# Startup reordered across the engines, and the field-row DMAs moved from the SP queue to the Activation queue

A Trainium2 kernel in raw Bass, reviewed for correctness before it was run.

## The reference

~~~python
import numpy as np
import jax
import jax.numpy as jnp
def _softmax(x, axis=-1):
    return jax.nn.softmax(x, axis=axis)
def _gelu(x):
    return jax.nn.gelu(x, approximate=True)
def _silu(x):
    return jax.nn.silu(x)
def _sigmoid(x):
    return jax.nn.sigmoid(x)
def _layernorm(x, axis=-1, eps=1e-05):
    m = jnp.mean(x, axis=axis, keepdims=True)
    v = jnp.var(x, axis=axis, keepdims=True)
    return (x - m) / jnp.sqrt(v + eps)
def _scatter_add(tgt, idx, src, axis=0):
    return tgt.at[idx].add(src)
def _segment_sum(src, seg, n):
    return jax.ops.segment_sum(src, seg, n)
kernel_name = 'mk_rec_standalone_d1_rec_r8_ae1014'
def setup_inputs(seed: int=0):
    np.random.seed(seed)
    _w = jnp.asarray
    def _rec_inputs():
        import jax
        import jax.numpy as jnp
        _rk = jax.random.key(seed)
        r_x0 = -0.000520686 + 1.00062 * jax.random.normal(jax.random.fold_in(_rk, 1), (2048, 32, 32), jnp.float32)
        return r_x0
    r_x0 = _rec_inputs()
    def _L0_rec_setup():
        import jax, jax.numpy as jnp
        import numpy as np
        B, M, D = (256, 32, 32)
        H1, H2 = (128, 64)
        def _cin_layer(x0, x, kernel):
            m = x0.shape[1]
            h_prev = x.shape[1]
            W = kernel.reshape(m, h_prev, kernel.shape[1])
            return jnp.einsum('bmd,bhd,mho->bod', x0, x, W)
        key = jax.random.key(seed)
        ks = jax.random.split(key, 5)
        x0 = jax.random.normal(ks[0], (B, M, D), dtype=jnp.float32)
        k1 = jax.random.normal(ks[1], (M * M, M), dtype=jnp.float32) * 0.05
        k2 = jax.random.normal(ks[2], (M * M, H1), dtype=jnp.float32) * 0.05
        k3 = jax.random.normal(ks[3], (M * H1, H2), dtype=jnp.float32) * 0.05
        kf = jax.random.normal(ks[4], (M + H1 + H2, 1), dtype=jnp.float32) * 0.05
        return {'x0': x0, 'k1': k1, 'k2': k2, 'k3': k3, 'kf': kf}
    _L0_rec_all = _L0_rec_setup()
    _L0_rec_in = {k: v for k, v in _L0_rec_all.items() if k in ('k1', 'k2', 'k3', 'kf')}
    del _L0_rec_all
    return {'r_x0': r_x0, 'L0_rec_k1': _L0_rec_in['k1'], 'L0_rec_k2': _L0_rec_in['k2'], 'L0_rec_k3': _L0_rec_in['k3'], 'L0_rec_kf': _L0_rec_in['kf']}
def reference(r_x0, L0_rec_k1, L0_rec_k2, L0_rec_k3, L0_rec_kf):
    import jax
    import jax.numpy as jnp
    def _L0_rec_ref(x0, k1, k2, k3, kf):
        import jax, jax.numpy as jnp
        import numpy as np
        B, M, D = (256, 32, 32)
        H1, H2 = (128, 64)
        def _cin_layer(x0, x, kernel):
            m = x0.shape[1]
            h_prev = x.shape[1]
            W = kernel.reshape(m, h_prev, kernel.shape[1])
            return jnp.einsum('bmd,bhd,mho->bod', x0, x, W)
        x = x0
        finals = []
        for k in (k1, k2, k3):
            x = _cin_layer(x0, x, k)
            finals.append(jnp.sum(x, axis=-1))
        finals = jnp.concatenate(finals, axis=-1)
        logit = finals @ kf
        return logit
    y = _L0_rec_ref(r_x0, L0_rec_k1, L0_rec_k2, L0_rec_k3, L0_rec_kf)
    return y
_drawn_inputs = setup_inputs
def setup_inputs(seed=0):
    import zlib
    import numpy as np
    out = dict(_drawn_inputs(seed))
    spreads = {}
    factors = {}
    for name, (base, spread) in spreads.items():
        noise = np.random.default_rng([zlib.crc32(name.encode()), seed]).standard_normal(out[name].shape)
        drawn = base * np.exp(spread * noise) if base else spread * noise
        out[name] = jnp.asarray(drawn.astype(out[name].dtype))
    for name, factor in factors.items():
        out[name] = (out[name] * factor).astype(out[name].dtype)
    return out
~~~

## The kernel before

This version passed the check below.

~~~python
from contextlib import ExitStack
import numpy as np
import concourse.bass as bass
from concourse import mybir
F32 = mybir.dt.float32
BF16 = mybir.dt.bfloat16
ALU = mybir.AluOpType
ACT = mybir.ActivationFunctionType
AX = mybir.AxisListType
B, M, D = 2048, 32, 32
H1, H2 = 128, 64
G = M
Q = 4
P = Q * M
CHUNK = 512
CHUNKS = 4
SLAB = CHUNKS * CHUNK
SLABS = B * D // SLAB
PAIR = SLAB // 2
BCH = CHUNK // D
WRAP = 2 * M
NBUF = 4
ZERO, A, B_, C = (0, 0), (9, 2), (6, 6), (7, 8)
UV, UW, VW, WW = range(4)
TILES = 4
FIRST = {UV: (ZERO, A), UW: (ZERO, B_), VW: (A, C), WW: (B_, C)}
SECOND = {UW: (ZERO, C), VW: (A, B_)}
HALFWAY = slice((Q - 1) * M, P)
def index(pair, q, i):
    return tuple((i + first + step * q) % M for first, step in pair)
def rows_of_tables():
    orders = [[index(FIRST[t], q, i) for q in range(Q) for i in range(M)] for t in range(TILES)]
    rows = [[a * M + c for a, c in o] for o in orders] + [[c * M + a for a, c in o] for o in orders]
    return np.array(rows + [[(p % M) * (M + 1) for p in range(P)]])
def selections():
    pick = np.zeros((M, Q, M), np.float32)
    fold = np.zeros((Q, M, M), np.float32)
    home, fix = {}, np.zeros((P, 2, 2, P), np.float32)
    for q in range(Q):
        for i in range(M):
            for m in index((B_, C), q, i):
                pick[m, q, i] += 1
                fold[q, i, m] += 1
            for n, t in enumerate((UV, WW)):
                home[frozenset(index(FIRST[t], q, i))] = (n, q * M + i)
    for source, t in enumerate((UW, VW)):
        for q in range(Q):
            for i in range(M):
                n, row = home[frozenset(index(SECOND[t], q, i))]
                fix[q * M + i, n, source, row] += 1
    return (np.tile(pick.reshape(M, P), (CHUNKS, 1)),
            np.concatenate([fix.reshape(P, 4 * P), fold.reshape(P, M)], axis=1))
def wait(engine, semaphore, value):
    if not isinstance(value, int) or value > 0:
        engine.wait_ge(semaphore, value)
def cin_kernel(nc, u_rows, v_rows, x_chunks, k1g, k2t, k3f, kf, pick, fixes, out, t_tab):
    with ExitStack() as ctx:
        def sb(name, shape, dt=F32):
            return ctx.enter_context(nc.sbuf_tensor(name, shape, dt))
        def pb(name, shape):
            return ctx.enter_context(nc.psum_tensor(name, shape, F32))
        def sem(name):
            return ctx.enter_context(nc.semaphore(name))
        us = [sb(f"u_{n}", [P, SLAB]) for n in range(NBUF)]
        vs = [sb(f"v_{n}", [P, SLAB]) for n in range(NBUF)]
        xc = [sb(f"xc_{n}", [P, CHUNK]) for n in range(NBUF)]
        feat = [sb(f"feat_{p}", [P, SLAB]) for p in range(2)]
        prod = [sb(f"prod_{p}", [P, TILES, SLAB]) for p in range(2)]
        ysb = [sb(f"ysb_{p}", [P, CHUNK]) for p in range(2)]
        xy = [sb(f"xy_{p}", [P, CHUNK]) for p in range(2)]
        k3s = prod[1][:, 0:2, :].rearrange("h t n -> h (t n)")[:, 0:(M + 1) * H2].rearrange("h (m o) -> h m o", o=H2)
        k3kf = prod[1][:, 2, :].rearrange("h (m o) -> h m o", o=H2)
        k2s = prod[1][:, 3, 0:M * G]
        idle = sb("idle", [P, CHUNK], BF16)
        vk = sb("vk", [H1, M + 1])
        ts = sb("ts", [M + 1, M * G])
        k1s = sb("k1s", [P, 2 * TILES + 1, G])
        tl = sb("tl", [P, TILES, G])
        tr = sb("tr", [P, TILES, G])
        td = sb("td", [M, G])
        w = sb("w", [P, TILES, 2 * G])
        wf = sb("wf", [P, G])
        kf1 = sb("kf1", [P, 1])
        picks = sb("picks", [P, P])
        fixs = sb("fixs", [P, 4 * P + M])
        ones = sb("ones", [P, CHUNKS])
        sums = sb("sums", [P, SLABS * BCH])
        result = sb("result", [CHUNKS, SLABS * BCH])
        acc = [[pb(f"acc_{p}_{h}", [P, CHUNK]) for h in range(2)] for p in range(2)]
        rot = pb("rot", [P, SLAB])
        t_ps = [acc[0][1][2 * M * n:2 * M * n + M + 1, :] for n in range(2)]
        fixes_ps = [acc[1][h][:, 0:2 * G].rearrange("p (n g) -> p n g", g=G) for h in range(2)]
        fold_ps = [acc[1][0][2 * M:3 * M, 2 * G:3 * G], acc[1][1][0:M, 2 * G:3 * G]]
        k2_in, kf2_in, kf1_in = (sem(n) for n in ("k2_in", "kf2_in", "kf1_in"))
        k3_in = [sem(f"k3_in{half}") for half in range(2)]
        pick_in, fix_in, k1_in = sem("pick_in"), sem("fix_in"), sem("k1_in")
        first_in = [sem(f"first_in{half}") for half in range(2)]
        uv_in = [sem(f"uv_in{n}") for n in range(NBUF)]
        xc_in = [sem(f"xc_in{n}") for n in range(NBUF)]
        feat_in = [sem(f"feat_in{p}") for p in range(2)]
        t_out, t_first_in, t_vw_in, t_last_in, t_ww_in, td_in, lin_in = (
            sem(n) for n in ("t_out", "t_first_in", "t_vw_in", "t_last_in", "t_ww_in", "td_in", "lin_in"))
        stored = sem("stored")
        cleared, idle_ready, ones_ready = sem("cleared"), sem("idle_ready"), sem("ones_ready")
        k3kf_ready, k3kf_last, v_ready = sem("k3kf_ready"), sem("k3kf_last"), sem("v_ready")
        t_ready, ts_ready = sem("t_ready"), sem("ts_ready")
        w_ready = [sem(f"w_ready{h}") for h in range(2)]
        fix_ready = [sem(f"fix_ready{h}") for h in range(2)]
        fixed = [sem(f"fixed{h}") for h in range(2)]
        fold_ready = [sem(f"fold_ready{h}") for h in range(2)]
        wf_ready = [sem(f"wf_ready{h}") for h in range(2)]
        rot_ready = sem("rot_ready")
        uv_ready = sem("uv_ready")
        squares_ready = sem("squares_ready")
        products_ready = sem("products_ready")
        feat_ready = sem("feat_ready")
        acc_ready = sem("acc_ready")
        y_ready = sem("y_ready")
        xy_ready = sem("xy_ready")
        sums_ready = sem("sums_ready")
        logits_ready, result_ready = sem("logits_ready"), [sem(f"result_ready{n}") for n in range(2)]
        block = ctx.enter_context(nc.Block())
        def rows_of(x, s, rows, columns, first=0, width=None):
            return bass.AP(tensor=x.tensor, offset=s * (P * columns) + first,
                           ap=[[columns, rows], [1, width or columns]])
        def table(left, right):
            (a, da), (c, dc) = left, right
            return bass.AP(tensor=t_tab.tensor, offset=(a * WRAP + c) * G,
                           ap=[[(da * WRAP + dc) * G, Q], [(WRAP + 1) * G, M], [1, G]])
        def pair(n):
            return slice(n * PAIR, (n + 1) * PAIR)
        def chunk(c):
            return slice(c * CHUNK, (c + 1) * CHUNK)
        def quad(c):
            return slice(c * M, (c + 1) * M)
        whole = t_tab.rearrange("p m g -> p (m g)")
        K3_HALVES = [slice(0, 1 + M // 2), slice(1 + M // 2, 1 + M)]
        POOL_V = slice(3 * M // 4, M)
        LOGIT_PARTS = [(0, SLABS - 1), (SLABS - 1, SLABS)]
        @block.sync
        def _(sp):
            def load_xc(s, n):
                sp.dma_start(xc[n][:], rows_of(x_chunks, s, P, CHUNK)).then_inc(xc_in[n], 16)
            def load(s, n):
                sp.dma_start(us[n][:], rows_of(u_rows, s, P, SLAB)).then_inc(uv_in[n], 16)
                sp.dma_start(vs[n][:], rows_of(v_rows, s, P, SLAB)).then_inc(uv_in[n], 16)
            def place_fields(s, p):
                fields = rows_of(u_rows, s, M, SLAB)
                sp.wait_ge(feat_ready, s + 1)
                sp.dma_start(feat[p][quad(1), :], fields).then_inc(feat_in[p], 16)
            for half in range(2):
                sp.dma_start(k3s[:, K3_HALVES[half], :], k3f[:, K3_HALVES[half], :]).then_inc(k3_in[half], 16)
            sp.dma_start(k2s, k2t).then_inc(k2_in, 16)
            load_xc(0, 0)
            for half in (1, 0):
                for r, x in ((us, u_rows), (vs, v_rows)):
                    sp.dma_start(r[0][:, pair(half)], rows_of(x, 0, P, SLAB, half * PAIR, PAIR)
                                 ).then_inc(first_in[half], 16)
            load_xc(1, 1)
            sp.wait_ge(ts_ready, 2)
            for copy in range(2):
                sp.dma_start(whole[copy * M:(copy + 1) * M, :].rearrange("p (copy n) -> p copy n", copy=2),
                             ts[0:M, :].rearrange("p (one n) -> p one n", one=1).to_broadcast([M, 2, M * G])
                             ).then_inc(t_out, 16)
            sp.dma_start(us[1][:], rows_of(u_rows, 1, P, SLAB)).then_inc(uv_in[1], 16)
            sp.wait_ge(t_out, 32)
            sp.dma_start(tl[:, UW, :], table(*FIRST[UW])).then_inc(t_first_in, 16)
            sp.dma_start(tr[:, UW, :], table(*FIRST[UW][::-1])).then_inc(t_first_in, 16)
            sp.dma_start(tl[:, WW, :], table(*FIRST[WW])).then_inc(t_last_in, 16)
            sp.dma_start(vs[1][:], rows_of(v_rows, 1, P, SLAB)).then_inc(uv_in[1], 16)
            place_fields(0, 0)
            for s in range(2, NBUF):
                load_xc(s, s)
                load(s, s)
            def fetch(s, n, more=True):
                if not isinstance(s, int) or s > NBUF:
                    place_fields(s - NBUF, n % 2)
                if more:
                    sp.wait_ge(rot_ready, s - NBUF + 1)
                    load_xc(s, n)
                    read = 4 * (s - NBUF + 1)
                    sp.wait_ge(uv_ready, read)
                    sp.wait_ge(products_ready, read)
                    load(s, n)
            for n in range(NBUF):
                fetch(NBUF + n, n)
            with sp.Fori(2, SLABS // NBUF) as it:
                for n in range(NBUF):
                    fetch(NBUF * it + n, n)
            for n in range(NBUF):
                fetch(SLABS + n, n, more=False)
            for n, (s0, s1) in enumerate(LOGIT_PARTS):
                sp.wait_ge(result_ready[n], 1)
                sp.dma_start(bass.AP(tensor=out.tensor, offset=s0 * CHUNKS * BCH,
                                     ap=[[BCH, CHUNKS], [CHUNKS * BCH, s1 - s0], [1, BCH]]),
                             result[:, s0 * BCH:s1 * BCH].rearrange("c (s n) -> c s n", n=BCH)).then_inc(stored, 16)
            sp.wait_ge(stored, 32)
        @block.scalar
        def _(act):
            def square_w(s, p, n):
                nc.scalar.activation(prod[p][:, WW, pair(n)], rot[:, pair(n)], ACT.Square).then_inc(squares_ready, 1)
            def square_fields(s, p, n):
                wait(act, acc_ready, s - 1)
                if p == 0:
                    wait(act, feat_in[0], 0)
                nc.scalar.activation(feat[p][:], us[n][:], ACT.Square).then_inc(feat_ready, 1)
            def take_y(s, p):
                act.wait_ge(acc_ready, s + 1)
                wait(act, xy_ready, s - 1)
                nc.scalar.activation(ysb[p][:], acc[p][1][:], ACT.Identity, bias=kf1[:]).then_inc(y_ready, 1)
            act.dma_start(vk[:, M:M + 1], kf[M:M + H1, :]).then_inc(kf2_in, 16)
            act.dma_start(kf1[:], bass.AP(tensor=kf.tensor, offset=0, ap=[[0, CHUNKS], [1, M], [1, 1]])
                          ).then_inc(kf1_in, 16)
            act.wait_ge(k3_in[0], 16)
            act.dma_start(picks[:], pick).then_inc(pick_in, 16)
            act.dma_start(k1s[:], k1g).then_inc(k1_in, 16)
            act.dma_start(fixs[:], fixes).then_inc(fix_in, 16)
            act.wait_ge(rot_ready, 1)
            square_w(0, 0, 0)
            act.wait_ge(t_ready, 1)
            nc.scalar.copy(ts[:, CHUNK:], t_ps[1]).then_inc(ts_ready, 1)
            act.wait_ge(ts_ready, 2)
            act.wait_ge(cleared, 1)
            act.dma_start(wf[quad(1), :], ts[M:M + 1, :]).then_inc(lin_in, 16)
            for half in range(2):
                act.wait_ge(first_in[half], 32)
            act.wait_ge(products_ready, 2)
            square_w(0, 0, 1)
            act.wait_ge(t_out, 32)
            act.dma_start(tl[:, VW, :], table(*FIRST[VW])).then_inc(t_first_in, 16)
            act.dma_start(tl[:, UV, :], table(*FIRST[UV])).then_inc(t_last_in, 16)
            act.dma_start(tr[:, UV, :], table(*FIRST[UV][::-1])).then_inc(t_last_in, 16)
            square_fields(0, 0, 0)
            act.wait_ge(kf1_in, 16)
            def step(it, n):
                s = NBUF * it + n
                p, q = n % 2, (n + 1) % 2
                if not isinstance(s, int) or s >= 1:
                    take_y(s - 1, q)
                if not isinstance(s, int) or s + 1 < SLABS:
                    act.wait_ge(rot_ready, s + 2)
                    wait(act, acc_ready, s)
                    square_w(s + 1, q, 0)
                    m, turn = (n + 1) % NBUF, it + (n + 1) // NBUF
                    wait(act, uv_in[m], 32 * turn + (32 if m else 0))
                    square_fields(s + 1, q, m)
                    act.wait_ge(products_ready, 4 * (s + 1) + 2)
                    square_w(s + 1, q, 1)
            for n in range(NBUF):
                step(0, n)
            with act.Fori(1, SLABS // NBUF - 1) as it:
                for n in range(NBUF):
                    step(it, n)
            for n in range(NBUF):
                step(SLABS // NBUF - 1, n)
            take_y(SLABS - 1, (SLABS - 1) % 2)
            s0, s1 = LOGIT_PARTS[0]
            act.wait_ge(logits_ready, 1)
            nc.scalar.copy(result[:, s0 * BCH:s1 * BCH], rot[0:CHUNKS, s0 * BCH:s1 * BCH]).then_inc(result_ready[0], 1)
        @block.gpsimd
        def _(pool):
            pool.wait_ge(k3_in[0], 16)
            pool.wait_ge(k3_in[1], 16)
            nc.gpsimd.tensor_tensor(k3kf[:, POOL_V, :], k3s[:, 1 + POOL_V.start:1 + M, :],
                                    k3s[:, 0:1, :].to_broadcast([H1, M // 4, H2]), ALU.mult).then_inc(k3kf_last, 1)
            def multiply_uv(p, n, half):
                nc.gpsimd.tensor_tensor(prod[p][:, UV, pair(half)], us[n][:, pair(half)], vs[n][:, pair(half)],
                                        ALU.mult).then_inc(uv_ready, 2)
            for half in (1, 0):
                pool.wait_ge(first_in[half], 32)
                multiply_uv(0, 0, half)
            pool.wait_ge(t_out, 32)
            pool.dma_start(tr[:, VW, :], table(*FIRST[VW][::-1])).then_inc(t_vw_in, 16)
            pool.dma_start(tr[:, WW, :], table(*FIRST[WW][::-1])).then_inc(t_ww_in, 16)
            pool.dma_start(td[:], bass.AP(tensor=t_tab.tensor, offset=0,
                                          ap=[[(WRAP + 1) * G, M], [1, G]])).then_inc(td_in, 16)
            pool.wait_ge(wf_ready[1], 1)
            def step(it, n):
                s = NBUF * it + n
                if isinstance(s, int) and s + 1 == SLABS:
                    return
                m, turn = (n + 1) % NBUF, it + (n + 1) // NBUF
                wait(pool, uv_in[m], 32 * turn + (32 if m else 0))
                wait(pool, acc_ready, s)
                for half in range(2):
                    multiply_uv((n + 1) % 2, m, half)
            for n in range(NBUF):
                step(0, n)
            with pool.Fori(1, SLABS // NBUF - 1) as it:
                for n in range(NBUF):
                    step(it, n)
            for n in range(NBUF):
                step(SLABS // NBUF - 1, n)
        @block.vector
        def _(dve):
            nc.vector.memset(idle[:], 0.0).then_inc(idle_ready, 1)
            nc.vector.memset(wf[:], 0.0).then_inc(cleared, 1)
            nc.vector.memset(ones[:], 0.0).then_inc(ones_ready, 1)
            dve.wait_ge(ones_ready, 1)
            for c in range(CHUNKS):
                nc.vector.memset(ones[quad(c), c:c + 1], 1.0).then_inc(ones_ready, 1)
            for n, ms in enumerate((slice(0, M // 2), slice(M // 2, POOL_V.start))):
                dve.wait_ge(k3_in[n], 16)
                nc.vector.tensor_tensor(k3kf[:, ms, :], k3s[:, 1 + ms.start:1 + ms.stop, :],
                                        k3s[:, 0:1, :].to_broadcast([H1, ms.stop - ms.start, H2]), ALU.mult
                                        ).then_inc(k3kf_ready, 1)
                dve.wait_ge(k3kf_ready, n + 1)
                nc.vector.tensor_reduce(vk[:, ms], k3kf[:, ms, :], AX.X, ALU.add).then_inc(v_ready, 1)
            dve.wait_ge(k3kf_last, 1)
            nc.vector.tensor_reduce(vk[:, POOL_V], k3kf[:, POOL_V, :], AX.X, ALU.add).then_inc(v_ready, 1)
            def columns(h):
                return slice(h * G, (h + 1) * G)
            def add_tables(h, tiles, left, right):
                nc.vector.tensor_tensor(w[:, tiles, columns(h)], left, right, ALU.add).then_inc(w_ready[h], 1)
            def halve(h, left, count):
                dve.wait_ge(w_ready[h], count)
                nc.vector.tensor_copy(w[HALFWAY, VW, columns(h)], left).then_inc(w_ready[h], 1)
            def subtract_fixes(h, count):
                dve.wait_ge(w_ready[h], count)
                dve.wait_ge(fix_ready[h], 2)
                for n, t in enumerate((UV, WW)):
                    nc.vector.tensor_tensor(w[:, t, columns(h)], w[:, t, columns(h)], fixes_ps[h][:, n, :],
                                            ALU.subtract).then_inc(fixed[h], 1)
                dve.wait_ge(fixed[h], 2)
                nc.vector.tensor_scalar(w[:, WW, columns(h)], w[:, WW, columns(h)], 0.5, None, ALU.mult
                                        ).then_inc(fixed[h], 1)
            def fold_squares(h, rows, given):
                dve.wait_ge(fold_ready[h], 1)
                dve.wait_ge(cleared, 1)
                nc.vector.tensor_tensor(wf[rows, :], given, fold_ps[h], ALU.subtract).then_inc(wf_ready[h], 1)
            def multiply_w(s, p, n):
                for half in (1, 0):
                    if isinstance(s, int) and s == 0:
                        dve.wait_ge(first_in[half], 32)
                    if half == 0:
                        dve.wait_ge(squares_ready, 2 * s + 1)
                    for t, r in ((UW, us), (VW, vs)):
                        nc.vector.tensor_tensor(prod[p][:, t, pair(half)], rot[:, pair(half)], r[n][:, pair(half)],
                                                ALU.mult).then_inc(products_ready, 1)
            def multiply_xy(s, p):
                dve.wait_ge(y_ready, s + 1)
                wait(dve, sums_ready, s - 1)
                nc.vector.tensor_tensor(xy[p][:], acc[p][0][:], ysb[p][:], ALU.mult).then_inc(xy_ready, 1)
                dve.wait_ge(xy_ready, s + 1)
                nc.vector.tensor_reduce(sums[:, bass.ds(s * BCH, BCH)], xy[p][:].rearrange("p (b d) -> p b d", d=D),
                                        AX.X, ALU.add).then_inc(sums_ready, 1)
            dve.wait_ge(k1_in, 16)
            add_tables(0, slice(0, TILES), k1s[:, 0:TILES, :], k1s[:, TILES:2 * TILES, :])
            halve(0, k1s[HALFWAY, VW, :], 1)
            dve.wait_ge(t_ready, 1)
            nc.vector.tensor_copy(ts[:, 0:CHUNK], t_ps[0]).then_inc(ts_ready, 1)
            subtract_fixes(0, 2)
            fold_squares(0, quad(2), k1s[quad(2), 2 * TILES, :])
            dve.wait_ge(rot_ready, 1)
            multiply_w(0, 0, 0)
            dve.wait_ge(t_first_in, 16 * 3)
            dve.wait_ge(t_vw_in, 16)
            add_tables(1, slice(UW, VW + 1), tl[:, UW:VW + 1, :], tr[:, UW:VW + 1, :])
            halve(1, tl[HALFWAY, VW, :], 1)
            dve.wait_ge(t_last_in, 16 * 3)
            dve.wait_ge(t_ww_in, 16)
            for t in (UV, WW):
                add_tables(1, t, tl[:, t, :], tr[:, t, :])
            subtract_fixes(1, 4)
            dve.wait_ge(td_in, 16)
            fold_squares(1, quad(0), td[:])
            def step(it, n):
                s = NBUF * it + n
                p, q = n % 2, (n + 1) % 2
                if not isinstance(s, int) or s >= 1:
                    multiply_xy(s - 1, q)
                if not isinstance(s, int) or s + 1 < SLABS:
                    dve.wait_ge(rot_ready, s + 2)
                    m, turn = (n + 1) % NBUF, it + (n + 1) // NBUF
                    wait(dve, uv_in[m], 32 * turn + (32 if m else 0))
                    multiply_w(s + 1, q, m)
            for n in range(NBUF):
                step(0, n)
            with dve.Fori(1, SLABS // NBUF - 1) as it:
                for n in range(NBUF):
                    step(it, n)
            for n in range(NBUF):
                step(SLABS // NBUF - 1, n)
            multiply_xy(SLABS - 1, (SLABS - 1) % 2)
            s0, s1 = LOGIT_PARTS[1]
            dve.wait_ge(logits_ready, 2)
            nc.vector.tensor_copy(result[:, s0 * BCH:s1 * BCH], rot[0:CHUNKS, CHUNK:CHUNK + (s1 - s0) * BCH]
                                  ).then_inc(result_ready[1], 1)
        @block.tensor
        def _(pe):
            def rotate(n):
                for c in range(CHUNKS):
                    mm = nc.tensor.matmul(rot[:, chunk(c)], picks[quad(c), :], xc[n][quad(c), :], start=True, stop=True)
                mm.then_inc(rot_ready, 1)
            def contract(s, h, p, tiles, first, count=None):
                for t in tiles:
                    if t == UV:
                        pe.wait_ge(uv_ready, 4 * s + 4)
                    elif t == WW:
                        pe.wait_ge(squares_ready, 2 * s + 2)
                    else:
                        pe.wait_ge(products_ready, 4 * s + (3 if t == UW else 4))
                    if h == 1 and t == VW and count is not None:
                        pe.wait_ge(feat_ready, s + 1)
                        pe.wait_ge(feat_in[p], count)
                    for c in range(CHUNKS):
                        nc.tensor.matmul(acc[p][h][quad(c), :], w[:, t, h * G:(h + 1) * G], prod[p][:, t, chunk(c)],
                                         start=(t == first), stop=False, skip_group_check=True)
            def features(p):
                for h, rows in ((0, slice(2 * M, 4 * M)), (1, slice(0, 2 * M))):
                    for c in range(CHUNKS):
                        mm = nc.tensor.matmul(acc[p][h][quad(c), :], wf[rows, :], feat[p][rows, chunk(c)], start=False,
                                              stop=True, skip_group_check=True)
                mm.then_inc(acc_ready, 1)
            def fixes_of(h):
                for n in range(2):
                    for source, t in enumerate((UW, VW)):
                        at = (2 * n + source) * P
                        mm = nc.tensor.matmul(fixes_ps[h][:, n, :], fixs[:, at:at + P], w[:, t, h * G:(h + 1) * G],
                                              start=(source == 0), stop=(source == 1))
                    mm.then_inc(fix_ready[h], 1)
            def fold(h):
                pe.wait_ge(fixed[h], 3)
                nc.tensor.matmul(fold_ps[h], fixs[:, 4 * P:], w[:, WW, h * G:(h + 1) * G], start=True, stop=True
                                 ).then_inc(fold_ready[h], 1)
            def logits(n):
                s0, s1 = LOGIT_PARTS[n]
                nc.tensor.matmul(rot[0:CHUNKS, n * CHUNK:n * CHUNK + (s1 - s0) * BCH], ones[:],
                                 sums[:, s0 * BCH:s1 * BCH], start=True, stop=True).then_inc(logits_ready, 1)
            def keep_clock_up(times):
                with pe.Fori(0, times):
                    for _ in range(4):
                        nc.tensor.matmul(acc[0][0][:], idle[:, 0:P], idle[:], start=True, stop=True)
            pe.wait_ge(idle_ready, 1)
            keep_clock_up(8)
            pe.wait_ge(pick_in, 16)
            pe.wait_ge(xc_in[0], 16)
            rotate(0)
            pe.wait_ge(v_ready, 3)
            pe.wait_ge(kf2_in, 16)
            pe.wait_ge(k2_in, 16)
            for n in range(2):
                mm = nc.tensor.matmul(t_ps[n], vk[:], k2s[:, n * CHUNK:(n + 1) * CHUNK], start=True, stop=True)
            mm.then_inc(t_ready, 1)
            pe.wait_ge(w_ready[0], 2)
            pe.wait_ge(fix_in, 16)
            fixes_of(0)
            keep_clock_up(3)
            fold(0)
            contract(0, 0, 0, (WW, UV), WW)
            pe.wait_ge(xc_in[1], 16)
            pe.wait_ge(products_ready, 4)
            rotate(1)
            contract(0, 0, 0, (UW, VW), WW)
            pe.wait_ge(w_ready[1], 2)
            pe.wait_ge(ts_ready, 2)
            fixes_of(1)
            contract(0, 1, 0, (UW, VW), UW)
            fold(1)
            contract(0, 1, 0, (UV, WW), UW)
            pe.wait_ge(feat_ready, 1)
            pe.wait_ge(feat_in[0], 16)
            for h in range(2):
                pe.wait_ge(wf_ready[h], 1)
            pe.wait_ge(lin_in, 16)
            features(0)
            def step(it, n):
                s = NBUF * it + n
                p = n % 2
                if not isinstance(s, int) or s + 1 < SLABS:
                    m, turn = (n + 1) % NBUF, it + (n + 1) // NBUF
                    pe.wait_ge(xc_in[m], 16 * (turn + 1))
                    pe.wait_ge(products_ready, 4 * s + 4)
                    pe.wait_ge(squares_ready, 2 * s + 2)
                    rotate(m)
                wait(pe, xy_ready, s - 1)
                for h in range(2):
                    contract(s, h, p, (UV, WW, UW, VW), UV, 32 * it + 16 * (n // 2 + 1))
                features(p)
            for n in range(1, NBUF):
                step(0, n)
            with pe.Fori(1, SLABS // NBUF - 1) as it:
                for n in range(NBUF):
                    step(it, n)
            for n in range(NBUF):
                step(SLABS // NBUF - 1, n)
            pe.wait_ge(ones_ready, 1 + CHUNKS)
            pe.wait_ge(sums_ready, SLABS - 1)
            logits(0)
            pe.wait_ge(sums_ready, SLABS)
            logits(1)
def kernel(r_x0, L0_rec_k1, L0_rec_k2, L0_rec_k3, L0_rec_kf):
    import concourse.bacc as bacc
    from concourse.bass_utils import run_bass_kernel_spmd
    x = np.asarray(r_x0).transpose(1, 0, 2).reshape(M, SLABS, SLAB).transpose(1, 0, 2)
    pick, fixes = selections()
    def shifted(shift):
        first, step = shift
        return np.ascontiguousarray(x[:, [(i + first + step * q) % M for q in range(Q) for i in range(M)]])
    arrays = {
        "u_rows": shifted(ZERO),
        "v_rows": shifted(A),
        "x_chunks": np.ascontiguousarray(x.reshape(SLABS, M, CHUNKS, CHUNK).transpose(0, 2, 1, 3)),
        "k1g": np.ascontiguousarray(np.asarray(L0_rec_k1)[rows_of_tables()].transpose(1, 0, 2)),
        "k2t": np.ascontiguousarray(np.asarray(L0_rec_k2).T),
        "k3f": np.concatenate([np.tile(np.asarray(L0_rec_kf)[M + H1:].reshape(1, 1, H2), (H1, 1, 1)),
                               np.asarray(L0_rec_k3).reshape(M, H1, H2).transpose(1, 0, 2)], axis=1),
        "kf": np.ascontiguousarray(L0_rec_kf),
        "pick": pick,
        "fixes": fixes,
    }
    nc = bacc.Bacc("TRN2", target_bir_lowering=False, num_devices=1)
    ins = [nc.dram_tensor(n, a.shape, mybir.dt.from_np(a.dtype), kind="ExternalInput").ap()
           for n, a in arrays.items()]
    out = nc.dram_tensor("logit", (B, 1), F32, kind="ExternalOutput").ap()
    t_tab = nc.dram_tensor("t_tab", (WRAP, WRAP, G), F32, kind="Internal").ap()
    cin_kernel(nc, *ins, out, t_tab)
    return run_bass_kernel_spmd(nc, [arrays], core_ids=[0]).results[0]["logit"]
~~~

## The change

The change shortens the prologue. The table product `t_ps` now comes before the first rotation, its DRAM copy is issued by the Activation engine as soon as `ts` is complete, and the eight table gathers are split between SP and Activation, with none left on the Pool queue. The first slab's UW and VW products are computed and contracted early, while the weight fixes are still in progress. In the steady state Activation places the raw field rows into `feat` after it squares them, so the SP queue only refills the input buffers.

~~~diff
--- before.py
+++ after.py
@@ -97,10 +97,10 @@
         first_in = [sem(f"first_in{half}") for half in range(2)]
         uv_in = [sem(f"uv_in{n}") for n in range(NBUF)]
         xc_in = [sem(f"xc_in{n}") for n in range(NBUF)]
         feat_in = [sem(f"feat_in{p}") for p in range(2)]
-        t_out, t_first_in, t_vw_in, t_last_in, t_ww_in, td_in, lin_in = (
-            sem(n) for n in ("t_out", "t_first_in", "t_vw_in", "t_last_in", "t_ww_in", "td_in", "lin_in"))
+        t_out, t_first_in, t_last_in, td_in, lin_in = (
+            sem(n) for n in ("t_out", "t_first_in", "t_last_in", "td_in", "lin_in"))
         stored = sem("stored")
         cleared, idle_ready, ones_ready = sem("cleared"), sem("idle_ready"), sem("ones_ready")
         k3kf_ready, k3kf_last, v_ready = sem("k3kf_ready"), sem("k3kf_last"), sem("v_ready")
         t_ready, ts_ready = sem("t_ready"), sem("ts_ready")
@@ -143,53 +143,46 @@
                 sp.dma_start(xc[n][:], rows_of(x_chunks, s, P, CHUNK)).then_inc(xc_in[n], 16)
             def load(s, n):
                 sp.dma_start(us[n][:], rows_of(u_rows, s, P, SLAB)).then_inc(uv_in[n], 16)
                 sp.dma_start(vs[n][:], rows_of(v_rows, s, P, SLAB)).then_inc(uv_in[n], 16)
-            def place_fields(s, p):
-                fields = rows_of(u_rows, s, M, SLAB)
-                sp.wait_ge(feat_ready, s + 1)
-                sp.dma_start(feat[p][quad(1), :], fields).then_inc(feat_in[p], 16)
             for half in range(2):
                 sp.dma_start(k3s[:, K3_HALVES[half], :], k3f[:, K3_HALVES[half], :]).then_inc(k3_in[half], 16)
             sp.dma_start(k2s, k2t).then_inc(k2_in, 16)
+            sp.dma_start(picks[:], pick).then_inc(pick_in, 16)
             load_xc(0, 0)
             for half in (1, 0):
                 for r, x in ((us, u_rows), (vs, v_rows)):
                     sp.dma_start(r[0][:, pair(half)], rows_of(x, 0, P, SLAB, half * PAIR, PAIR)
                                  ).then_inc(first_in[half], 16)
+                if half == 1:
+                    sp.dma_start(k1s[:], k1g).then_inc(k1_in, 16)
+                    sp.dma_start(fixs[:], fixes).then_inc(fix_in, 16)
             load_xc(1, 1)
-            sp.wait_ge(ts_ready, 2)
-            for copy in range(2):
-                sp.dma_start(whole[copy * M:(copy + 1) * M, :].rearrange("p (copy n) -> p copy n", copy=2),
-                             ts[0:M, :].rearrange("p (one n) -> p one n", one=1).to_broadcast([M, 2, M * G])
-                             ).then_inc(t_out, 16)
             sp.dma_start(us[1][:], rows_of(u_rows, 1, P, SLAB)).then_inc(uv_in[1], 16)
             sp.wait_ge(t_out, 32)
             sp.dma_start(tl[:, UW, :], table(*FIRST[UW])).then_inc(t_first_in, 16)
             sp.dma_start(tr[:, UW, :], table(*FIRST[UW][::-1])).then_inc(t_first_in, 16)
             sp.dma_start(tl[:, WW, :], table(*FIRST[WW])).then_inc(t_last_in, 16)
+            sp.dma_start(tr[:, WW, :], table(*FIRST[WW][::-1])).then_inc(t_last_in, 16)
+            sp.wait_ge(t_first_in, 16 * 4)
+            sp.wait_ge(t_last_in, 16 * 4)
             sp.dma_start(vs[1][:], rows_of(v_rows, 1, P, SLAB)).then_inc(uv_in[1], 16)
-            place_fields(0, 0)
             for s in range(2, NBUF):
                 load_xc(s, s)
                 load(s, s)
-            def fetch(s, n, more=True):
-                if not isinstance(s, int) or s > NBUF:
-                    place_fields(s - NBUF, n % 2)
-                if more:
-                    sp.wait_ge(rot_ready, s - NBUF + 1)
-                    load_xc(s, n)
-                    read = 4 * (s - NBUF + 1)
-                    sp.wait_ge(uv_ready, read)
-                    sp.wait_ge(products_ready, read)
-                    load(s, n)
+            def fetch(s, n):
+                sp.wait_ge(rot_ready, s - NBUF + 1)
+                load_xc(s, n)
+                read = 4 * (s - NBUF + 1)
+                sp.wait_ge(uv_ready, read)
+                sp.wait_ge(products_ready, read)
+                sp.wait_ge(feat_ready, s - NBUF + 1)
+                load(s, n)
             for n in range(NBUF):
                 fetch(NBUF + n, n)
             with sp.Fori(2, SLABS // NBUF) as it:
                 for n in range(NBUF):
                     fetch(NBUF * it + n, n)
-            for n in range(NBUF):
-                fetch(SLABS + n, n, more=False)
             for n, (s0, s1) in enumerate(LOGIT_PARTS):
                 sp.wait_ge(result_ready[n], 1)
                 sp.dma_start(bass.AP(tensor=out.tensor, offset=s0 * CHUNKS * BCH,
                                      ap=[[BCH, CHUNKS], [CHUNKS * BCH, s1 - s0], [1, BCH]]),
@@ -200,38 +193,42 @@
             def square_w(s, p, n):
                 nc.scalar.activation(prod[p][:, WW, pair(n)], rot[:, pair(n)], ACT.Square).then_inc(squares_ready, 1)
             def square_fields(s, p, n):
                 wait(act, acc_ready, s - 1)
-                if p == 0:
-                    wait(act, feat_in[0], 0)
                 nc.scalar.activation(feat[p][:], us[n][:], ACT.Square).then_inc(feat_ready, 1)
+            def place_fields(s, p):
+                fields = bass.AP(tensor=u_rows.tensor, offset=s * (P * SLAB), ap=[[SLAB, M], [1, SLAB]])
+                act.wait_ge(feat_ready, s + 1)
+                act.dma_start(feat[p][quad(1), :], fields).then_inc(feat_in[p], 16)
             def take_y(s, p):
                 act.wait_ge(acc_ready, s + 1)
                 wait(act, xy_ready, s - 1)
                 nc.scalar.activation(ysb[p][:], acc[p][1][:], ACT.Identity, bias=kf1[:]).then_inc(y_ready, 1)
             act.dma_start(vk[:, M:M + 1], kf[M:M + H1, :]).then_inc(kf2_in, 16)
             act.dma_start(kf1[:], bass.AP(tensor=kf.tensor, offset=0, ap=[[0, CHUNKS], [1, M], [1, 1]])
                           ).then_inc(kf1_in, 16)
-            act.wait_ge(k3_in[0], 16)
-            act.dma_start(picks[:], pick).then_inc(pick_in, 16)
-            act.dma_start(k1s[:], k1g).then_inc(k1_in, 16)
-            act.dma_start(fixs[:], fixes).then_inc(fix_in, 16)
-            act.wait_ge(rot_ready, 1)
-            square_w(0, 0, 0)
             act.wait_ge(t_ready, 1)
             nc.scalar.copy(ts[:, CHUNK:], t_ps[1]).then_inc(ts_ready, 1)
             act.wait_ge(ts_ready, 2)
+            for copy in range(2):
+                act.dma_start(whole[copy * M:(copy + 1) * M, :].rearrange("p (copy n) -> p copy n", copy=2),
+                              ts[0:M, :].rearrange("p (one n) -> p one n", one=1).to_broadcast([M, 2, M * G])
+                              ).then_inc(t_out, 16)
+            act.wait_ge(rot_ready, 1)
+            square_w(0, 0, 0)
+            act.wait_ge(products_ready, 2)
+            square_w(0, 0, 1)
+            act.wait_ge(t_out, 32)
+            act.dma_start(tl[:, VW, :], table(*FIRST[VW])).then_inc(t_first_in, 16)
+            act.dma_start(tr[:, VW, :], table(*FIRST[VW][::-1])).then_inc(t_first_in, 16)
+            act.dma_start(tl[:, UV, :], table(*FIRST[UV])).then_inc(t_last_in, 16)
+            act.dma_start(tr[:, UV, :], table(*FIRST[UV][::-1])).then_inc(t_last_in, 16)
             act.wait_ge(cleared, 1)
             act.dma_start(wf[quad(1), :], ts[M:M + 1, :]).then_inc(lin_in, 16)
             for half in range(2):
                 act.wait_ge(first_in[half], 32)
-            act.wait_ge(products_ready, 2)
-            square_w(0, 0, 1)
-            act.wait_ge(t_out, 32)
-            act.dma_start(tl[:, VW, :], table(*FIRST[VW])).then_inc(t_first_in, 16)
-            act.dma_start(tl[:, UV, :], table(*FIRST[UV])).then_inc(t_last_in, 16)
-            act.dma_start(tr[:, UV, :], table(*FIRST[UV][::-1])).then_inc(t_last_in, 16)
             square_fields(0, 0, 0)
+            place_fields(0, 0)
             act.wait_ge(kf1_in, 16)
             def step(it, n):
                 s = NBUF * it + n
                 p, q = n % 2, (n + 1) % 2
@@ -245,8 +242,9 @@
                     wait(act, uv_in[m], 32 * turn + (32 if m else 0))
                     square_fields(s + 1, q, m)
                     act.wait_ge(products_ready, 4 * (s + 1) + 2)
                     square_w(s + 1, q, 1)
+                    place_fields(s + 1, q)
             for n in range(NBUF):
                 step(0, n)
             with act.Fori(1, SLABS // NBUF - 1) as it:
                 for n in range(NBUF):
@@ -269,10 +267,8 @@
             for half in (1, 0):
                 pool.wait_ge(first_in[half], 32)
                 multiply_uv(0, 0, half)
             pool.wait_ge(t_out, 32)
-            pool.dma_start(tr[:, VW, :], table(*FIRST[VW][::-1])).then_inc(t_vw_in, 16)
-            pool.dma_start(tr[:, WW, :], table(*FIRST[WW][::-1])).then_inc(t_ww_in, 16)
             pool.dma_start(td[:], bass.AP(tensor=t_tab.tensor, offset=0,
                                           ap=[[(WRAP + 1) * G, M], [1, G]])).then_inc(td_in, 16)
             pool.wait_ge(wf_ready[1], 1)
             def step(it, n):
@@ -327,10 +323,10 @@
             def fold_squares(h, rows, given):
                 dve.wait_ge(fold_ready[h], 1)
                 dve.wait_ge(cleared, 1)
                 nc.vector.tensor_tensor(wf[rows, :], given, fold_ps[h], ALU.subtract).then_inc(wf_ready[h], 1)
-            def multiply_w(s, p, n):
-                for half in (1, 0):
+            def multiply_w(s, p, n, halves=(1, 0)):
+                for half in halves:
                     if isinstance(s, int) and s == 0:
                         dve.wait_ge(first_in[half], 32)
                     if half == 0:
                         dve.wait_ge(squares_ready, 2 * s + 1)
@@ -343,23 +339,22 @@
                 nc.vector.tensor_tensor(xy[p][:], acc[p][0][:], ysb[p][:], ALU.mult).then_inc(xy_ready, 1)
                 dve.wait_ge(xy_ready, s + 1)
                 nc.vector.tensor_reduce(sums[:, bass.ds(s * BCH, BCH)], xy[p][:].rearrange("p (b d) -> p b d", d=D),
                                         AX.X, ALU.add).then_inc(sums_ready, 1)
+            dve.wait_ge(t_ready, 1)
+            nc.vector.tensor_copy(ts[:, 0:CHUNK], t_ps[0]).then_inc(ts_ready, 1)
+            dve.wait_ge(rot_ready, 1)
+            multiply_w(0, 0, 0, (1,))
             dve.wait_ge(k1_in, 16)
             add_tables(0, slice(0, TILES), k1s[:, 0:TILES, :], k1s[:, TILES:2 * TILES, :])
             halve(0, k1s[HALFWAY, VW, :], 1)
-            dve.wait_ge(t_ready, 1)
-            nc.vector.tensor_copy(ts[:, 0:CHUNK], t_ps[0]).then_inc(ts_ready, 1)
+            multiply_w(0, 0, 0, (0,))
             subtract_fixes(0, 2)
             fold_squares(0, quad(2), k1s[quad(2), 2 * TILES, :])
-            dve.wait_ge(rot_ready, 1)
-            multiply_w(0, 0, 0)
-            dve.wait_ge(t_first_in, 16 * 3)
-            dve.wait_ge(t_vw_in, 16)
+            dve.wait_ge(t_first_in, 16 * 4)
             add_tables(1, slice(UW, VW + 1), tl[:, UW:VW + 1, :], tr[:, UW:VW + 1, :])
             halve(1, tl[HALFWAY, VW, :], 1)
-            dve.wait_ge(t_last_in, 16 * 3)
-            dve.wait_ge(t_ww_in, 16)
+            dve.wait_ge(t_last_in, 16 * 4)
             for t in (UV, WW):
                 add_tables(1, t, tl[:, t, :], tr[:, t, :])
             subtract_fixes(1, 4)
             dve.wait_ge(td_in, 16)
@@ -432,27 +427,27 @@
                     for _ in range(4):
                         nc.tensor.matmul(acc[0][0][:], idle[:, 0:P], idle[:], start=True, stop=True)
             pe.wait_ge(idle_ready, 1)
             keep_clock_up(8)
-            pe.wait_ge(pick_in, 16)
-            pe.wait_ge(xc_in[0], 16)
-            rotate(0)
             pe.wait_ge(v_ready, 3)
             pe.wait_ge(kf2_in, 16)
             pe.wait_ge(k2_in, 16)
             for n in range(2):
                 mm = nc.tensor.matmul(t_ps[n], vk[:], k2s[:, n * CHUNK:(n + 1) * CHUNK], start=True, stop=True)
             mm.then_inc(t_ready, 1)
+            pe.wait_ge(pick_in, 16)
+            pe.wait_ge(xc_in[0], 16)
+            rotate(0)
+            keep_clock_up(3)
             pe.wait_ge(w_ready[0], 2)
             pe.wait_ge(fix_in, 16)
             fixes_of(0)
-            keep_clock_up(3)
+            contract(0, 0, 0, (UW, VW), UW)
+            pe.wait_ge(xc_in[1], 16)
+            pe.wait_ge(squares_ready, 2)
+            rotate(1)
             fold(0)
-            contract(0, 0, 0, (WW, UV), WW)
-            pe.wait_ge(xc_in[1], 16)
-            pe.wait_ge(products_ready, 4)
-            rotate(1)
-            contract(0, 0, 0, (UW, VW), WW)
+            contract(0, 0, 0, (UV, WW), UW)
             pe.wait_ge(w_ready[1], 2)
             pe.wait_ge(ts_ready, 2)
             fixes_of(1)
             contract(0, 1, 0, (UW, VW), UW)
~~~

## The check

The check is the build for the chip, then a run in the instruction-level simulator with its race detector on. The run must end, and the outputs must be finite and agree with the reference within bounds. The ways it can end:

A. it passes
B. a data race: two accesses to the same memory (SBUF, PSUM or DRAM) that nothing orders, a PSUM bank conflict among them
C. a semaphore race: a wait that different increments can meet, or an increment or clear that is not ordered with a wait and can change what the wait sees
D. deadlock or hang: instructions wait on each other for ever, whether the build finds the cycle, the simulator stops, or the run times out
E. NaN or inf turns up in an output or on the way
F. wrong values: finite, but they differ from the reference by more than the check allows
G. a read of memory that was never written or still holds another tile's data, or an access out of bounds
H. the build refuses the kernel: no space, an operand or instruction that the hardware rules do not allow, or a check of the builder such as low-precision accumulation
I. the chip stops the program with an error

## The review, before the run

**`feat`, the moved DMA (least trusted).** `square_fields` writes `feat[p]`. `place_fields` then overwrites `quad(1)` behind `act.wait_ge(feat_ready, s + 1)`, so the engine write and the DMA write are ordered even though both start from Activation.
- PE reads slab s after `feat_in[p]` reaches `32 * it + 16 * (n // 2 + 1)`, which is 16·(s//2+1). Slab 0 is placed in the prologue and slabs 1 to 31 in steps 0 to 30. Each parity gets 16 DMAs, 256 in all, and the last wait is 32·7+32 = 256.
- Reuse: `square_fields(s + 1)` waits for `acc_ready` at s. That follows `features` of slab s-1, which itself followed the `feat_in` wait. The old DMA and the old reads are both finished.
- The hand-written AP equals `rows_of(u_rows, s, M, SLAB)`. The loop reaches s+1 = 28 and the static tail reaches 31, so it stays in bounds.

**`us`/`vs` refill.** SP used to learn that Activation had read `us` from the wait inside its own `place_fields`. `fetch` now has `sp.wait_ge(feat_ready, s - NBUF + 1)` beside `uv_ready` and `products_ready` at 4·(s-3). All three readers are covered, and so are their earlier waits on `uv_in`. `xc` is guarded by `rot_ready`.

**Table gathers.** `t_first_in` receives UW left and right from SP and VW left and right from Activation, 64 in total. `t_last_in` receives WW and UV likewise, also 64. DVE and SP wait for the full 64, so no partial mix can satisfy a wait. Every gather follows `t_out` 32. The copies into `t_tab` follow Activation's own wait for `ts_ready` 2.

**`rot` in slab 0.** DVE takes half 1 (banks 2 and 3) while Activation squares half 0 (banks 0 and 1). Activation's half 1 waits for `products_ready` 2, and DVE's half 0 waits for `squares_ready` 1. `rotate(1)` follows the VW contraction's wait for `products_ready` 4 and the new `pe.wait_ge(squares_ready, 2)`. No bank is shared and no reader is left behind.

**`acc` in the prologue.**
- The clock-keeping matmuls end before `contract(0, 0, 0, (UW, VW), UW)`, which starts each quadrant with `start=True`. The later `(UV, WW)` call passes `first=UW`, so it accumulates.
- `fold(0)` and `rotate(1)` sit between the two calls but write other banks.
- UW and VW weights need only `w_ready[0]` 2, because the fixes change only UV and WW. The later contraction follows `fold(0)`, which waits for `fixed[0]` 3.
- `fixes_ps` and `fold_ps` alternate between PE and DVE through `fix_ready`, `fixed` and `fold_ready`.
- `acc[0][1]`, which held `t_ps`, is reused after `ts_ready` 2. The two `t_ps` copies lie in different quadrants.

**`prod[1]` as scratch.** `k2s` is read before `t_ready`, which Activation awaits before writing WW. DVE waited for `k3kf_last` before its later writes, and Pool waits for `wf_ready[1]`. All are safe.

**Deadlock.**
- SP issues `picks`, `xc`, the first halves, `k1s` and `fixs` before its first wait.
- `t_out` needs only k3, k2, kf and DVE's early copy.
- Activation's gathers need `products_ready` 2, which needs `rot_ready` 1 and `first_in[1]`. Neither depends on SP passing its 64-count waits or on `vs[1]`.
- PE's `squares_ready` 2 and DVE's `squares_ready` 1 come from Activation before it needs `rot_ready` 2.
- In the steady state the DMA for slab s is issued in step s-1, before `take_y(s)` needs it.

**Uninitialised reads and operands.** `wf` is cleared before the `lin_in` DMA. Each moved load keeps its own semaphore and consumer wait. The `tr` gathers have the same shape as those already on SP and Activation. `table` for reversed WW reaches row 7+24+31 = 62 and column 55, inside 64.

**Numerics.** Only the fp32 summation order of slab 0 changes.

The remaining doubt is the register-offset DMA inside Activation's loop. The same form was already used in SP's loop.

A 0.90, B 0.03, C 0.015, D 0.02, E 0.003, F 0.01, G 0.007, H 0.01, I 0.005

Forecast: A

## The result

The version passed the check. It also gave the right result on a Trainium2 chip.

## Which parts matter

Each of these was run through the same check:

- the change without its part at lines 223 to 249 (from `act.wait_ge(cleared, 1)`) of the kernel before: deadlocked ("DeadlockException: Deadlock detected! / simulate(): machine quiescent with 40 timeline(s) still parked — deadlock: /   core 0 I-215: parked on SemWait { wait: SyncWait { sync_type: semaphore, id: 120, ant_name: Some("t_out"), wait_mode: sem_ge_imm, wait_value: Some(32), wait_reg: None }, receive_overhead_ns: 4 }")

## Why

**What the left-out part shows.** The change moves the two DMAs that copy `ts` into `t_tab` from SP to Activation: `act.dma_start(whole[copy * M:(copy + 1) * M, :]` … `).then_inc(t_out, 16)`. They are the only increments of `t_out`.

- The run without the part at lines 223 to 249 keeps SP's copies deleted and does not add Activation's. Nothing then raises `t_out`.
- In code order the waiters are SP after its load of `us[1]`, Activation before its table gathers, and Pool after its two `multiply_uv` calls.
- There is no holder further down any stream. This is a missing producer, not a cycle.
- The tool names `t_out` at 32, which fits. Which of the three waits is I-215 is not settled.
- The same part also carries the new `square_w(0, 0, 0)` and both calls of `place_fields`. Whether their absence would stop the kernel by itself was not run.

Everything below is read from the code. Each slip named is not run.

**Startup has no cycle.** SP comes to `sp.wait_ge(t_out, 32)` only after issuing k3, `k2s`, `picks`, `xc[0]`, the slab 0 halves, `k1s` and `fixs`. Its later waits for 64 need Activation's four gathers. Those need `products_ready` 2, which needs `rot_ready` 1 and `first_in[1]`. All of that is fed by DMAs SP has already issued and by the load of `vk` behind `kf2_in`, which Activation issues first; PE's first rotation now follows the table product that waits for it.

**Gather counts.** `t_first_in` and `t_last_in` each get two SP and two Activation DMAs, 4 × 16 = 64. DVE waits with `16 * 4`. Leaving the old `16 * 3` would let three finished gathers, or parts of all four, release the add while one table tile is incomplete.

**`us` refill.** In the version before, `place_fields` in SP's stream made SP wait until Activation had read `us`. The new `sp.wait_ge(feat_ready, s - NBUF + 1)` in `fetch` replaces that. `uv_ready` and `products_ready` cover only Pool and DVE. DVE's last products wait for a square issued before `square_fields`, so they do not imply that read is over. Without the new wait, the load could overwrite `us[n]` under Activation.

**`feat`.** The DMA follows the square through `act.wait_ge(feat_ready, s + 1)`. Slab s+1 rewrites the buffer after `acc_ready` s, hence after `features` of slab s-1, which waited for that slab's full `feat_in` count. Two DMAs of one parity are never in flight together. Each parity gets 16 × 16 = 256, and PE's last wait is 32·7 + 32 = 256. The deleted `wait(act, feat_in[0], 0)` emitted nothing, because the helper skips an integer 0.

**`rot` before `rotate(1)`.** Earlier, the WW contraction supplied `squares_ready` 2 and an explicit wait supplied `products_ready` 4. The new order has UW and VW first, so the explicit wait is now `pe.wait_ge(squares_ready, 2)` and the VW contraction supplies the products. Keeping the old explicit wait would have left Activation's second square unordered with the rotation.

**`acc[0][0]`.** `contract(0, 0, 0, (UW, VW), UW)` starts the sums, and the later call also passes `UW`, so it accumulates. Passing `UV` there would start again and lose the first two terms, by the Trainium skill's PSUM page. The early contraction may read the weights after `w_ready[0]` 2 because `subtract_fixes` writes only UV and WW.

## On a chip

The chip run gave the right result, so for this version nothing about correctness on that run is left open; speed is not shown. A simulator pass alone would leave open whether real DMA completion timing keeps to the same orders. The Trainium skill's DMA page says transfers on one queue are not ordered and only the full semaphore count means the data has landed, and each moved DMA's consumer waits for that count.

## The review in hindsight

The forecast was right. Three steps decided it. The review counted the four gathers on each semaphore, "64 in total". It saw that "SP used to learn that Activation had read `us` from the wait inside its own `place_fields`" and found the replacement in `fetch`. It also followed the startup waits to DMAs that SP issues before its first wait.

One line is too short: "`t_out` needs only k3, k2, kf and DVE's early copy." The table product also needs Pool's `k3kf_last`, through DVE's third `v_ready`, and `ts_ready` 2 needs Activation's own copy. None of these wait on `t_out`, so the conclusion stands.

The review gave its least trust to `feat`. The one run with a part left out stopped at `t_out`, so it neither confirms nor removes that worry separately. The passing check and the chip result cover it only as part of the whole version.

## What to carry to other kernels

When a DMA moves from one engine's stream to another, move its semaphore increment with it and check that every waiter still has a producer; the run with the part left out parked on `t_out` because nothing raised it. List also what the old stream's waits protected by side effect, such as a buffer refill that followed them. When transfers in flight together share one semaphore, wait for their full sum, since the Trainium skill's DMA page says a smaller count does not tell which bytes have landed.
